# A change to a kernel

A Trainium2 kernel in raw Bass. Each change is traced through the code before it is run; then its result is given, and at the end why.

## The inputs

From the reference program:

~~~python
kernel_name = 'mk_perceiver_d2_seqx_r8_4ee57b'
~~~

The reference program's inputs, by name, type and shape:

~~~text
x: float32 [16, 64, 256]
ctx_512: float32 [16, 128, 64]
L0_xattn_Wq: float32 [2048, 256]
L0_xattn_w_kc_q: float32 [16, 128, 192]
L0_xattn_w_kc_kv: float32 [16, 128, 64]
L0_xattn_W_qr: float32 [16, 192, 64]
L0_xattn_W_kr: float32 [16, 64, 64]
L0_xattn_Wo: float32 [256, 2048]
L0_attn_c_attn_w: float32 [256, 768]
L0_attn_c_attn_b: float32 [768]
L0_attn_c_proj_w: float32 [256, 256]
L0_attn_c_proj_b: float32 [256]
L0_attn_cam_gate: float32 [128]
L0_attn_cam_w0: float32 [1]
L0_attn_cam_w1: float32 [1]
L0_ffn_w_gate: float32 [1024, 256]
L0_ffn_w_up: float32 [1024, 256]
L0_ffn_w_down: float32 [256, 1024]
L0_ffn_ln_weight: float32 [1024]
L1_xattn_Wq: float32 [2048, 256]
L1_xattn_w_kc_q: float32 [16, 128, 192]
L1_xattn_w_kc_kv: float32 [16, 128, 64]
L1_xattn_W_qr: float32 [16, 192, 64]
L1_xattn_W_kr: float32 [16, 64, 64]
L1_xattn_Wo: float32 [256, 2048]
L1_attn_W_Q: float32 [16, 256, 128]
L1_attn_b_Q: float32 [16, 128]
L1_attn_W_K: float32 [16, 256, 128]
L1_attn_b_K: float32 [16, 128]
L1_attn_W_V: float32 [16, 256, 128]
L1_attn_b_V: float32 [16, 128]
L1_attn_W_O: float32 [16, 128, 256]
L1_attn_b_O: float32 [256]
L1_ffn_w_gating: float32 [2, 256, 1024]
L1_ffn_w_linear: float32 [1024, 256]
~~~

## The kernel

This version passes the check below. Parts that the changes do not touch are left out, as marked.

~~~python
from contextlib import ExitStack
import numpy as np
import concourse.bass as bass
from concourse import mybir
ALU = mybir.AluOpType
ACT = mybir.ActivationFunctionType
AX = mybir.AxisListType
F32 = mybir.dt.float32
F16 = mybir.dt.float16
BF16 = mybir.dt.bfloat16
F8 = mybir.dt.float8e4
P = 128
B, S, D = 16, 64, 256
L, DC, DCQ, R, K = 128, 64, 192, 64, 128
H = 16
PAIRS = H // 2
TILES = B * S // P
CC = D // P
TH = TILES // 2
BH = B // 2
# ... lines 21 to 31 left out
def wait(eng, sem, value):
    if isinstance(value, int) and value <= 0:
        return
    eng.wait_ge(sem, value)
# ... lines 36 to 38 left out
def accumulate(nc, out, factors):
    last = len(factors) - 1
    for n, (lhs, rhs) in enumerate(factors):
        mm = nc.tensor.matmul(out, lhs, rhs, start=(n == 0), stop=(n == last))
    return mm
def split_factors(hi, lo, other_hi, other_lo):
    return [(hi, other_hi), (hi, other_lo), (lo, other_hi)]
def normalise_steps(nc, g, tag, first_bank=6, store=None, groups=((0, TH), (TH, TILES))):
    m = g.m
    moments_done, rstd_done = g.sem(f"{tag}_moments"), g.sem(f"{tag}_rstd")
    normed, turned = g.sem(f"{tag}_normed"), g.sem(f"{tag}_turned")
# ... lines 50 to 61 left out
        rows = slice(*groups[q])
# ... lines 63 to 66 left out
        rows = slice(*groups[q])
# ... lines 68 to 118 left out
def rotate_keys_steps(nc, g, own):
# ... lines 120 to 142 left out
    bank = [g.bank[k][:] for k in (6, 7)]
# ... lines 144 to 162 left out
    keys = Fields()
    keys.sync, keys.gpsimd, keys.tensor, keys.scalar, keys.vector = sync, gpsimd, tensor, scalar, vector
# ... lines 165 to 173 left out
def latent_query_steps(nc, g, tag, done, first_bank, products=1):
    m = g.m
    hi_done, lo_done = g.sem(f"{tag}_q_hi"), g.sem(f"{tag}_q_lo")
    HD = P // 2
# ... lines 178 to 183 left out
    def low(dve, n, u, half):
        dve.wait_ge(hi_done, 2 * (2 * n + half) + 2)
        src = g.bank[first_bank + half][:].rearrange("p (b s) -> p b s", b=BH)
        for e in range(2):
            at = (slice(half * BH, (half + 1) * BH), 2 * n + e)
# ... lines 189 to 193 left out
def prepare_attention_weights(nc, g, own):
    m, a = g.m, g.a
    raw = own.enter_context(nc.sbuf_tensor("raw_attn", [P, CC, 3 * D], F32))
# ... lines 197 to 243 left out
        after(nc.gpsimd.tensor_tensor(out=inverse[:], in0=m.ffn_mean[:], in1=minus_one[:], op=ALU.pow))
# ... lines 245 to 253 left out
def cross_project_plain(nc, g):
    m, a = g.m, g.a
    Q2 = DCQ // 2
    with ExitStack() as own:
        def sb(name, shape, dt):
            return own.enter_context(nc.sbuf_tensor(name, shape, dt))
# ... lines 260 to 277 left out
        LOADS = 6
        KEY_GROUPS = {1: (0, 1), PAIRS - 2: (2, 3)}
        prep = prepare_attention_weights(nc, g, own)
        keys = rotate_keys_steps(nc, g, own)
# ... lines 282 to 310 left out
        def _(pe):
# ... lines 312 to 341 left out
            def project(n, u, half):
# ... lines 343 to 346 left out
                factors = []
                for c in range(CC):
                    xs = [x[:, c, half * TH:(half + 1) * TH, :] for x in (m.xt_hi, m.xt_lo)]
# ... lines 350 to 428 left out
def cross_attention(nc, g, tag, ahead=None):
    m = g.m
    HP = PAIRS // 2
    with ExitStack() as own:
        def sb(name, shape, dt):
            return own.enter_context(nc.sbuf_tensor(f"{tag}_{name}", shape, dt))
        probs = [sb(f"probs{u}", [P, PAIRS, L], F32) for u in range(2)]
        probs_t = [sb(f"probs_t{u}", [P, PAIRS, P], F32) for u in range(2)]
        keys = [sb(f"keys{u}", [P, DC], F32) for u in range(2)]
# ... lines 438 to 444 left out
        turned, turn_kept = g.sem(f"{tag}_turned"), g.sem(f"{tag}_turn_kept")
        keys_kept = g.sem(f"{tag}_keys")
        mixed, mix_high, mix_kept = g.sem(f"{tag}_mixed"), g.sem(f"{tag}_mix_high"), g.sem(f"{tag}_mix_kept")
# ... lines 448 to 451 left out
        turn_bank = [g.bank[k][:].rearrange("p (n l) -> p n l", n=HP) for k in (2, 3)]
        mix_bank, out_bank = g.bank[4][:], g.bank[5][:, 0:D]
        mix_view = mix_bank.rearrange("p (n s) -> p n s", n=PAIRS)
# ... lines 455 to 459 left out
        def tile_loop(eng, step, after=lambda i: None):
# ... lines 461 to 470 left out
        def _(pe):
# ... lines 472 to 478 left out
            def score(j, u):
                for q in range(2):
                    wait(pe, exped, 2 * j + q - 3)
                    for n in range(HP):
                        at = 2 * (q * HP + n)
# ... lines 484 to 487 left out
            def mix(b, u):
# ... lines 489 to 495 left out
            def output(t, u, v):
# ... lines 497 to 499 left out
                for n in range(u * HP, (u + 1) * HP):
                    hi, lo = (c[v][:, n, :, :].rearrange("p b s -> p (b s)") for c in (ctx_hi, ctx_lo))
                    factors = split_factors(hi, lo, m.out_hi[:, n, :], m.out_lo[:, n, :])
# ... lines 503 to 549 left out
        def _(pool):
            def step(i, v, head, middle, tail):
                if not head:
                    return
                for u in range(2):
# ... lines 555 to 557 left out
                    for q in range(2):
                        at = slice(q * HP, (q + 1) * HP)
# ... lines 560 to 569 left out
        def _(dve):
            def invert(j, u, q):
                at = slice(q * HP, (q + 1) * HP)
# ... lines 573 to 575 left out
            def step(i, v, head, middle, tail):
                for u in range(2):
                    j, b = 2 * i + u, 2 * i + u - 2
                    for q in range(2):
                        if middle:
                            at = slice(q * HP, (q + 1) * HP)
# ... lines 582 to 586 left out
                    if head:
                        for q in range(2):
                            at = slice(q * HP, (q + 1) * HP)
# ... lines 590 to 611 left out
def self_attention_cam(nc, g, ln):
    m = g.m
    SCALE = 1.0 / float(np.sqrt(D // H))
    with ExitStack() as own:
        def sb(name, shape, dt=F32):
            return own.enter_context(nc.sbuf_tensor(f"sa_{name}", shape, dt))
# ... lines 618 to 621 left out
        probs_t = [sb(f"probs_t{w}", [P, P]) for w in range(2)]
# ... lines 623 to 628 left out
        qk_done, v_done = g.sem("sa_qk_done"), g.sem("sa_v_done")
        qk_kept, v_kept = g.sem("sa_qk_kept"), g.sem("sa_v_kept")
# ... lines 631 to 635 left out
        turned = [g.sem(f"sa_turned{w}") for w in range(2)]
        turn_kept = [g.sem(f"sa_turn_kept{w}") for w in range(2)]
        cam_done, cam_tanh, cam_kept = g.sem("sa_cam_done"), g.sem("sa_cam_tanh"), g.sem("sa_cam_kept")
        mixed, mix_kept = g.sem("sa_mixed"), g.sem("sa_mix_kept")
# ... lines 640 to 642 left out
        v_bank, out_bank = g.bank[1][:, 0:D], g.bank[5][:, 0:D]
        score_bank = [g.bank[2][:, w * P:(w + 1) * P] for w in range(2)]
        turn_bank = [g.bank[3][:, 0:P], g.bank[6][:, 0:P]]
        cam_bank = g.bank[4][:, 0:P]
        mix_bank = g.bank[7][:, 0:D].rearrange("p (c n) -> p c n", c=CC)
# ... lines 648 to 670 left out
        def _(pe):
# ... lines 672 to 675 left out
            def project_qk(i):
                wait(pe, qk_kept, i)
                for k in range(4):
                    factors = []
# ... lines 680 to 684 left out
            def project_v(i):
                wait(pe, v_kept, i)
                factors = []
# ... lines 688 to 737 left out
        def _(act):
# ... lines 739 to 751 left out
            def step(i, u, head, tail, ahead):
# ... lines 753 to 770 left out
                if tail:
                    act.wait_ge(mixed, t + 1)
                    wait(act, out_done, t)
                    nc.scalar.activation(ctx_t[:], mix_bank, ACT.Copy).then_inc(mix_kept, 1)
            tile_loop(act, step)
        @block.vector
        def _(dve):
            dve.wait_ge(g.l0_loaded, 16 * L0_LOADS)
            nc.vector.scalar_tensor_tensor(layer_weight[:], m.cam_w1[:], 0.5, m.cam_w0[:],
                                           ALU.mult, ALU.add).then_inc(weighed, 1)
            dve.wait_ge(weighed, 2)
            nc.vector.tensor_scalar(sig[:], sig[:], 1.0, None, ALU.add).then_inc(weighed, 1)
# ... lines 783 to 786 left out
            def softmax_max(w, t):
# ... lines 788 to 791 left out
                nc.vector.tensor_tensor_reduce(
                    out=masked[w][:], in0=score_bank[w], in1=m.mask[:], scale=-SCALE, scalar=BIG,
                    op0=ALU.add, op1=ALU.min, accum_out=neg_max[w][:]).then_inc(maxed[w], 1)
# ... lines 795 to 800 left out
            def keep_qk(i, u):
                dve.wait_ge(qk_done, i + 1)
                wait(dve, scored[1], i - 1)
                nc.vector.tensor_tensor(qk[u][:], qk_bank, m.qk_bias[:].unsqueeze(2).broadcast_to([P, 4, P]),
                                        ALU.add).then_inc(qk_kept, 1)
            def keep_v(i, u):
                dve.wait_ge(v_done, i + 1)
                wait(dve, mixed, i - 1)
                nc.vector.tensor_tensor(v[u][:], v_bank, m.v_bias[:], ALU.add).then_inc(v_kept, 1)
            def step(i, u, head, tail, ahead):
# ... lines 811 to 833 left out
                if tail:
                    dve.wait_ge(out_done, t + 1)
                    dve.wait_ge(biased, 2)
                    nc.vector.tensor_tensor(m.x[:, t, :], m.x[:, t, :], out_bank,
                                            ALU.add).then_inc(added, 1)
# ... lines 839 to 841 left out
def ternary_ffn(nc, g):
    m = g.m
    FT, TWOS = FFN // P, TILES // 2
    with ExitStack() as own:
        def sb(name, shape, dt=F32):
            return own.enter_context(nc.sbuf_tensor(f"tf_{name}", shape, dt))
# ... lines 848 to 932 left out
        def _(act):
            def keep_x(q):
                act.wait_ge(x_turned, q + 1)
                nc.scalar.activation(x_t[:, :, q * TH:(q + 1) * TH, :], x_bank, ACT.Copy).then_inc(x_kept, 1)
# ... lines 937 to 942 left out
            def keep_h(t):
                act.wait_ge(h_turned, t + 1)
                wait(act, down_done, t - 1)
                nc.scalar.activation(h_t[t % 2][:], h_bank, ACT.Copy).then_inc(h_kept, 1)
# ... lines 947 to 962 left out
        def _(dve):
            def round_rows(q):
# ... lines 965 to 981 left out
                nc.vector.tensor_scalar(x_int[:, rows, :], rounded[:, rows, :], ROUND, QUANT_MAX,
                                        ALU.subtract, ALU.min).then_inc(x_ready, 1)
# ... lines 984 to 990 left out
            def mean_squares(k):
# ... lines 992 to 997 left out
                nc.vector.tensor_scalar(mean_sq[:, rows], mean_sq[:, rows], 1.0 / FFN, RMS_EPS,
                                        ALU.mult, ALU.add).then_inc(mean_done, 1)
            def round_h(k):
# ... lines 1001 to 1023 left out
                nc.vector.tensor_scalar(h_int[u][:], h[u][:], ROUND, QUANT_MAX,
                                        ALU.subtract, ALU.min).then_inc(h_ready, 1)
            def add(t):
                dve.wait_ge(down_done, t + 1)
                nc.vector.scalar_tensor_tensor(m.x[:, t, :], down_bank[t % 2], down_scale[:, t:t + 1],
                                               m.x[:, t, :], ALU.mult, ALU.add).then_inc(added, 1)
# ... lines 1030 to 1056 left out
def cross_project_rotary(nc, g):
    m, a = g.m, g.a
    QUADS, NCH, HALF = PAIRS // 2, 3, DCQ // 2
    UNITS = 2 * QUADS
    ORDER = (0, 2, 1)
    with ExitStack() as own:
        def sb(name, shape, dt=F32):
            return own.enter_context(nc.sbuf_tensor(f"r1_{name}", shape, dt))
# ... lines 1065 to 1071 left out
        turned = [sb(f"turned{r}", [P, 2, TH * P]) for r in range(3)]
        table_a, table_b = sb("table_a", [P, NCH, 2, S]), sb("table_b", [P, NCH, 2, S])
        loaded = g.r1_loaded
        tables, cleared = g.sem("r1_tables"), g.sem("r1_cleared")
# ... lines 1076 to 1086 left out
        LOADS, HD = 6, P // 2
# ... lines 1088 to 1095 left out
        def _(pool):
            for v in range(2):
                nc.gpsimd.memset(fold_outer[v][:], 0.0).then_inc(cleared, 1)
            ln.gpsimd(pool)
            for k in range(STEPS):
                pool.wait_ge(multiplied, 2 * k + 2)
                wait(pool, folded, k - 2)
                nc.gpsimd.tensor_tensor(out=turned[k % 3][:], in0=times_a[k % 2][:], in1=times_b[k % 2][:],
                                        op=ALU.add).then_inc(rotated, 1)
# ... lines 1105 to 1114 left out
        def _(pe):
# ... lines 1116 to 1125 left out
            def multiply_a(quad):
# ... lines 1127 to 1129 left out
                for w in range(2):
                    for c, p0, rows, h, f0 in A_PARTS:
                        at = w * HALF + f0
# ... lines 1133 to 1142 left out
            def big(k, w):
                unit, c = k // NCH, ORDER[k % NCH]
                quad, half = unit // 2, unit % 2
                if quad == 0 and k % NCH == 0 and w == 0:
                    pe.wait_ge(ln.ready, (half + 1) * ln.ready_count // 2)
# ... lines 1148 to 1151 left out
                factors = []
                for q in range(CC):
                    xs = [x[:, q, half * TH:(half + 1) * TH, :] for x in (m.xt_hi, m.xt_lo)]
                    ws = [t[quad % 2][:, q, w, c * P:(c + 1) * P] for t in (big_hi, big_lo)]
                    factors += split_factors(*ws, *xs)
                accumulate(nc, big_bank[index % 3], factors).then_inc(big_done, 1)
# ... lines 1158 to 1199 left out
        def _(act):
            def keep_g(quad, e):
# ... lines 1202 to 1204 left out
                for c in range(CC):
                    nc.scalar.activation(
                        big_hi[quad % 2][:, c, :, e * DCQ:(e + 1) * DCQ].rearrange("p w (h f) -> p w h f", h=2),
                        g_bank[c], ACT.Copy).then_inc(g_hi, 1)
            def keep_a(quad):
# ... lines 1210 to 1212 left out
                if quad < 2:
                    act.wait_ge(cleared, 2)
                nc.scalar.activation(fold_inner[v][:], a_bank[:, :, 1, :], ACT.Copy)
                for c, p0, rows, side in KEPT:
                    e = nc.scalar.activation(fold_outer[v][p0:p0 + rows, :, c // 2, side * DC:(side + 1) * DC],
                                             a_bank[p0:p0 + rows, :, c, :], ACT.Copy)
                e.then_inc(a_kept, 1)
            def keep_o(quad):
                act.wait_ge(o_done, quad + 1)
                nc.scalar.activation(m.out_hi[:, 2 * quad:2 * quad + 2, :], o_bank, ACT.Copy).then_inc(o_high, 1)
            def high(unit, side):
                act.wait_ge(folded, NCH * (unit + 1))
                n, half = 2 * (unit // 2) + side, unit % 2
                src = latent_bank[side][:].rearrange("p (b s) -> p b s", b=BH)
                for e in range(2):
                    nc.scalar.activation(m.q_stack[0:HD, half * BH:(half + 1) * BH, 2 * n + e, :],
                                         src[e * HD:(e + 1) * HD], ACT.Copy).then_inc(q_hi, 1)
# ... lines 1230 to 1249 left out
        def _(dve):
            def keep_g(quad, e):
                n = 2 * quad + e
                at = slice(e * DCQ, (e + 1) * DCQ)
                for c in range(CC):
                    dve.wait_ge(g_hi, CC * n + c + 1)
                    lo, hi = (t[quad % 2][:, c, :, at].rearrange("p w (h f) -> p w h f", h=2)
                              for t in (big_lo, big_hi))
                    ins = nc.vector.tensor_tensor(lo, g_bank[c], hi, ALU.subtract)
                ins.then_inc(g_lo, 1)
            def keep_o(quad):
                dve.wait_ge(o_high, quad + 1)
                pairs = slice(2 * quad, 2 * quad + 2)
                nc.vector.tensor_tensor(m.out_lo[:, pairs, :], o_bank, m.out_hi[:, pairs, :],
                                        ALU.subtract).then_inc(o_kept, 1)
            def rotate(k, w):
# ... lines 1266 to 1269 left out
                src = big_bank[index % 3].rearrange("p (b s) -> p b s", b=BH).unsqueeze(1)\
                    .broadcast_to([P, 2, BH, S])
                nc.vector.tensor_tensor(
                    (times_a, times_b)[w][k % 2][:].rearrange("p t (b s) -> p t b s", b=BH), src,
                    (table_a, table_b)[w][:, c].unsqueeze(2).broadcast_to([P, 2, BH, S]),
                    ALU.mult).then_inc(multiplied, 1)
            def low(unit, side):
                n, half = 2 * (unit // 2) + side, unit % 2
                dve.wait_ge(q_hi, 2 * (2 * unit + side) + 2)
                src = latent_bank[side][:].rearrange("p (b s) -> p b s", b=BH)
                for e in range(2):
                    at = (slice(half * BH, (half + 1) * BH), 2 * n + e)
                    nc.vector.tensor_tensor(m.q_stack[HD:P, at[0], at[1], :], src[e * HD:(e + 1) * HD],
                                            m.q_stack[0:HD, at[0], at[1], :], ALU.subtract).then_inc(q_lo, 1)
# ... lines 1284 to 1320 left out
def split_rotary_high(nc, g, act, n, f, trips):
    m = g.m
    act.wait_ge(g.ra_loaded[f % 2], 16 * trips)
    nc.scalar.activation(m.ra_w_hi[f][:], m.ra_raw[f % 2][:], ACT.Copy).then_inc(g.ra_w_high, 1)
def split_rotary_low(nc, g, pool, n, f):
    m = g.m
    pool.wait_ge(g.ra_w_high, n + 1)
    nc.gpsimd.tensor_tensor(out=m.ra_w_lo[f][:], in0=m.ra_raw[f % 2][:], in1=m.ra_w_hi[f][:],
                            op=ALU.subtract).then_inc(g.ra_split, 1)
# ... lines 1330 to 1341 left out
def self_attention_rotary(nc, g, ln):
    m, a = g.m, g.a
    SCALE = 1.0 / float(np.sqrt(P))
    HD = P // 2
    TP = TH // 2
    with ExitStack() as own:
        def sb(name, shape, dt=F32):
            return own.enter_context(nc.sbuf_tensor(f"ra_{name}", shape, dt))
        raw, bias, v_bias, wo = m.ra_raw, m.ra_bias, m.ra_v_bias, m.ra_wo
        cos, sin, mask, out_bias = m.ra_cos, m.ra_sin, m.ra_mask, m.ra_out_bias
        w_hi, w_lo = m.ra_w_hi, m.ra_w_lo
        direct = [[sb(f"direct{f}{k}", [P, TH, P]) for k in range(2)] for f in range(2)]
        crossed = [sb(f"crossed{k}", [P, TH, P]) for k in range(2)]
# ... lines 1355 to 1361 stand in the diff
        neg_max = [sb(f"neg_max{f}", [P, TH]) for f in range(2)]
        total = [sb(f"total{f}", [P, TH]) for f in range(2)]
        inverse = [sb(f"inverse{f}", [P, TH]) for f in range(2)]
        loaded, bias_loaded, v_bias_loaded, tables = g.ra_loaded, g.ra_bias_loaded, g.ra_v_bias_loaded, g.ra_tables
        biased, w_split, w_high = g.sem("ra_biased"), g.ra_split, g.ra_w_high
        qk_done, v_done, v_kept = g.sem("ra_qk_done"), g.sem("ra_v_done"), g.sem("ra_v_kept")
        crossing, roped = g.sem("ra_crossing"), g.sem("ra_roped")
# ... lines 1369 to 1375 stand in the diff
        summed, added = g.sem("ra_summed"), g.sem("ra_added")
# ... lines 1377 to 1384 stand in the diff
        def unit_loop(eng, step):
            for n in range(4):
                step(n, n % 4, 0, 0)
            with eng.Fori(1, H // 4) as i:
                for f in range(4):
# ... lines 1390 to 1397 left out
        def stages(n):
            if not isinstance(n, int):
# ... lines 1400 to 1402 left out
        def _(sp):
            def load_bias(n):
# ... lines 1405 to 1407 left out
                sp.dma_start(bias[v][:], a["l1_attn_b"][n % H]).then_inc(bias_loaded[v], 16)
            def load_v_bias(n):
                v = n % 2
                sp.wait_ge(v_bias_loaded[v], 16 * (n // 2))
                sp.wait_ge(mix_kept, n - 1)
                sp.dma_start(v_bias[v][:], a["l1_attn_bv"][n % H]).then_inc(v_bias_loaded[v], 16)
# ... lines 1414 to 1418 left out
                if 2 <= n - 2 < UNITS:
                    load_bias(n - 2)
                if 2 <= n - 5 < UNITS:
                    load_v_bias(n - 5)
            for k, name in enumerate(("l1_gate", "l1_up", "l1_down")):
# ... lines 1424 to 1430 stand in the diff
                nc.gpsimd.tensor_tensor(out=m.x[:, rows, :], in0=m.x[:, rows, :],
                                        in1=out_bias[:].unsqueeze(1).broadcast_to([P, TH, D]),
                                        op=ALU.add).then_inc(biased, 1)
            def step(n, f, i, half):
                project, score, mix, out = stages(n)
                e = f % 2
                if project:
                    for k in range(2):
                        pool.wait_ge(crossing, 2 * n + k + 1)
                        nc.gpsimd.tensor_tensor(out=direct[e][k][:], in0=direct[e][k][:],
                                                in1=crossed[k][:], op=ALU.add).then_inc(roped, 1)
                if score:
                    pool.wait_ge(inverted, n)
                    nc.gpsimd.tensor_tensor(out=probs[1 - e][:], in0=probs[1 - e][:],
                                            in1=inverse[1 - e][:].unsqueeze(2).broadcast_to([P, TH, S]),
                                            op=ALU.mult).then_inc(normed, 1)
                if not isinstance(n, int) or n + 2 < UNITS:
                    split_rotary_low(nc, g, pool, n + 2, (f + 2) % 4)
                if isinstance(n, int) and n in (H, UNITS - 4):
                    pool.wait_ge(tables, 64)
                    add_bias(0 if n == H else 1)
                if isinstance(n, int) and n < 4:
                    heads = slice(n * HQ, (n + 1) * HQ)
                    pool.wait_ge(wo_high, n + 1)
                    nc.gpsimd.tensor_tensor(out=wo_lo[:, heads, :], in0=wo[:, heads, :], in1=wo_hi[:, heads, :],
                                            op=ALU.subtract).then_inc(wo_low, 1)
            unit_loop(pool, step)
        @block.tensor
        def _(pe):
            def project_to(n, f, rows, k):
                wait(pe, crossing, 2 * n + k - 1)
                factors = []
                for c in range(CC):
                    xs = [x[:, c, rows, :] for x in (m.xt_hi, m.xt_lo)]
                    factors += split_factors(w_hi[f][:, k, c, :], w_lo[f][:, k, c, :], *xs)
                accumulate(nc, qk_bank[k][:], factors).then_inc(qk_done, 1)
            def output(n, e, half):
                pe.wait_ge(mix_kept, n - 2)
                pe.wait_ge(wo_low, 1 if isinstance(n, int) and n < 4 else 4)
                first, last = (isinstance(n, int) and (n - 3) % H == at for at in (0, H - 1))
# ... lines 1471 to 1473 left out
                head = (n - 3) % H if isinstance(n, int) else n - 3 - half * H
                for q in range(TP):
                    for k in range(2):
                        hi, lo = (z[1 - e][:, 2 * q + k, :] for z in (z_hi, z_lo))
                        factors = split_factors(hi, lo, wo_hi[:, head, :], wo_lo[:, head, :])
                        for j, (lhs, rhs) in enumerate(factors):
                            mm = nc.tensor.matmul(out_bank[q][:, k, :], lhs, rhs,
                                                  start=(first and k == 0 and j == 0),
                                                  stop=(last and j == len(factors) - 1), skip_group_check=True)
                mm.then_inc(summed, 1)
            def step(n, f, i, half):
                project, score, mix, out = stages(n)
                e = f % 2
                rows = slice(half * TH, (half + 1) * TH)
                if isinstance(n, int) and n == H:
                    pe.wait_ge(ln.ready, ln.ready_count)
                if project:
                    pe.wait_ge(w_split, n + 1)
                    project_to(n, f, rows, 0)
                if score:
                    pe.wait_ge(roped, 2 * n)
                    wait(pe, limited, n - 1)
                    for t in range(TH):
                        for b in range(2):
                            at, k = slice(b * S, (b + 1) * S), t % 2
                            mm = nc.tensor.matmul(score_bank[k * HD:(k + 1) * HD, t - k + b, :], direct[1 - e][0][:, t, at],
                                                  direct[1 - e][1][:, t, at], start=True, stop=True)
                    mm.then_inc(scored, 1)
                if project:
                    project_to(n, f, rows, 1)
                if mix:
                    pe.wait_ge(normed, n - 1)
                    wait(pe, turn_kept, n - 2)
                    for q in range(TP):
                        mm = nc.tensor.transpose(turn_bank[:, q * P:(q + 1) * P],
                                                 probs[e][:, 2 * q:2 * q + 2, :].rearrange("p t n -> p (t n)"),
                                                 m.ident[:])
                    mm.then_inc(turned, 1)
                if isinstance(n, int) and n == 2:
                    for k in (2, 3):
                        ln.transpose(pe, k)
                if out:
                    output(n, e, half)
                if project:
                    wait(pe, v_kept, n)
                    for t in range(TH):
                        factors = []
                        for c in range(CC):
                            xs = [x[:, c, half * TH + t, :] for x in (m.xt_hi, m.xt_lo)]
                            factors += split_factors(*xs, w_hi[f][:, 2, c, :], w_lo[f][:, 2, c, :])
                        mm = accumulate(nc, v_bank[:, t, :], factors)
                    mm.then_inc(v_done, 1)
# ... lines 1526 to 1535 stand in the diff
        def _(act):
            def step(n, f, i, half):
                project, score, mix, out = stages(n)
                e = f % 2
                if not isinstance(n, int) or n + 2 < UNITS:
                    wait(act, v_done, n - 1)
                    split_rotary_high(nc, g, act, n + 2, (f + 2) % 4, 2 * i + f // 2 + 2)
# ... lines 1543 to 1554 stand in the diff
                    for t in range(TH):
                        ins = nc.scalar.activation(probs[1 - e][:, t, :], masked[1 - e][:, t, :], ACT.Exp,
                                                   bias=neg_max[1 - e][:, t:t + 1], scale=-1.0,
                                                   accum_out=total[1 - e][:, t:t + 1])
                    ins.then_inc(exped, 1)
                if project:
                    act.wait_ge(v_done, n + 1)
                    wait(act, mixed, n - 3)
                    nc.scalar.activation(v_sb[f][:], v_bank, ACT.Copy).then_inc(v_kept, 1)
                if mix:
# ... lines 1565 to 1571 stand in the diff
                        ln.high(act, k)
                if isinstance(n, int) and n < 4:
                    act.wait_ge(g.ra_wo_loaded, 16)
                    heads = slice(n * HQ, (n + 1) * HQ)
                    nc.scalar.activation(wo_hi[:, heads, :], wo[:, heads, :], ACT.Copy).then_inc(wo_high, 1)
            unit_loop(act, step)
        @block.vector
        def _(dve):
            def rope(n, e, trips, k):
# ... lines 1581 to 1585 left out
                for dst, lo, out_lo, table, rows in (
                        (direct[e][k], 0, 0, cos, P), (crossed[k], HD, 0, sin, HD),
                        (crossed[k], 0, HD, sin, HD)):
                    ins = nc.vector.scalar_tensor_tensor(
                        dst[out_lo:out_lo + rows].rearrange("p t (b s) -> p (t b) s", b=2),
                        src[lo:lo + rows], bias[e][lo:lo + rows, k:k + 1],
                        table[lo:lo + rows].unsqueeze(1).broadcast_to([rows, BH, S]),
                        ALU.add, ALU.mult)
                ins.then_inc(crossing, 1)
            def step(n, f, i, half):
                project, score, mix, out = stages(n)
                e = f % 2
                if project:
                    rope(n, e, 2 * i + f // 2 + 1, 0)
                if score:
                    wait(dve, exped, n - 2)
                    dve.wait_ge(tables, 64)
                    dve.wait_ge(scored, n)
                    nc.vector.scalar_tensor_tensor(masked[1 - e][:], score_bank, -SCALE,
                                                   mask[:, 0:S].unsqueeze(1).broadcast_to([P, TH, S]),
                                                   ALU.mult, ALU.add).then_inc(limited, 1)
                    dve.wait_ge(limited, n)
                    nc.vector.tensor_reduce(neg_max[1 - e][:], masked[1 - e][:], AX.X, ALU.min).then_inc(maxed, 1)
                if project:
                    rope(n, e, 2 * i + f // 2 + 1, 1)
                if isinstance(n, int) and n == 0:
                    ln.statistics(dve, 1)
                if isinstance(n, int) and n == 1:
                    ln.scale(dve, 1)
                if isinstance(n, int) and n >= 3 and (n - 3) % H == H - 1:
                    dve.wait_ge(biased, (n - 3) // H + 1)
                    dve.wait_ge(summed, n - 2)
                    for q in range(TP):
                        at = slice((n - 3) // H * TH + 2 * q, (n - 3) // H * TH + 2 * q + 2)
                        nc.vector.tensor_tensor(m.x[:, at, :], m.x[:, at, :], out_bank[q],
                                                ALU.add).then_inc(added, 1)
                if score:
                    dve.wait_ge(exped, n)
                    wait(dve, normed, n - 2)
# ... lines 1625 to 1632 stand in the diff
                        ln.low(dve, k)
            dve.wait_ge(tables, 64)
            unit_loop(dve, step)
def gated_ffn_fp8(nc, g):
    m, a = g.m, g.a
    FT = FFN // P
    with ExitStack() as own:
        def sb(name, shape, dt=F32):
            return own.enter_context(nc.sbuf_tensor(f"gf_{name}", shape, dt))
# ... lines 1642 to 1655 left out
        def store_x8(turn, k):
            return nc.scalar.activation(x8[:, :, 2 * k:2 * k + 2, :], turn, ACT.Copy, saturate=False)
# ... lines 1658 to 1662 left out
        block = own.enter_context(nc.Block())
# ... lines 1664 to 1681 left out
        def _(pe):
            def step(i, u):
                v = 1 - u
                if has(i, 0):
                    for q in range(2):
                        cols = slice(q * 512, (q + 1) * 512)
                        wait(pe, gate_kept, 2 * (i - 1) + q + 1)
                        accumulate(nc, gate_bank[q], [(x8[:, c, i, :], w8[0][:, c, cols])
                                                      for c in range(CC)]).then_inc(gated, 1)
                        wait(pe, up_kept, 2 * (i - 1) + q + 1)
                        accumulate(nc, up_bank[q], [(x8[:, c, i, :], w8[1][:, c, cols])
                                                    for c in range(CC)]).then_inc(upped, 1)
                if has(i, 3):
                    pe.wait_ge(h_kept, i - 2)
                    wait(pe, down_kept, i - 3)
                    accumulate(nc, down_bank, [(h8[v][:, c, :], w8[2][:, c, :])
# ... lines 1698 to 1710 left out
        def _(act):
            def step(i, u):
                v = 1 - u
                if has(i, 0):
                    for q in range(2):
                        act.wait_ge(upped, 2 * i + q + 1)
                        wait(act, multiplied, 2 * (i - 2) + q + 1)
                        nc.scalar.activation(up[u][:, q, :], up_bank[q], ACT.Copy).then_inc(up_kept, 1)
# ... lines 1719 to 1721 left out
                if has(i, 3):
                    act.wait_ge(down_done, i - 2)
                    wait(act, added, i - 4)
                    nc.scalar.activation(down[v][:], down_bank, ACT.Copy).then_inc(down_kept, 1)
            for k in range(3):
                act.wait_ge(g.gf_loaded, 48)
                nc.scalar.activation(w8[k][:].rearrange("p a b -> p (a b)"), m.gf_raw[:, k, :], ACT.Copy,
# ... lines 1729 to 1732 left out
        def _(dve):
            def step(i, u):
# ... lines 1735 to 1752 left out
                if has(i, 4):
                    dve.wait_ge(down_kept, i - 3)
                    nc.vector.tensor_tensor(m.x[:, i - 4, :], m.x[:, i - 4, :], down[u][:],
                                            ALU.add).then_inc(added, 1)
            ln.vector(dve)
            tile_loop(dve, step)
def build_program(nc, a):
# ... lines 1760 to 1766 stand in the diff
        m.kcos, m.ksin = sb("kcos_sb", [P, DC]), sb("ksin_sb", [P, DC])
        m.ident, m.ident_h = sb("ident_sb", [P, P]), sb("ident_h_sb", [P, P], BF16)
        m.minus_half = sb("minus_half", [P, 1])
        m.kv2 = sb("kv2", [P, B, 2, DC])
        m.kvt_hi, m.kvt_lo = sb("kvt_hi", [P, B, L], F16), sb("kvt_lo", [P, B, L], F16)
        m.all_stats, m.all_moments = sb("all_stats", [P, TILES, 6]), sb("all_moments", [P, TILES, 2])
        m.all_var, m.all_rstd = sb("all_var", [P, TILES]), sb("all_rstd", [P, TILES])
        m.all_xn = sb("all_xn", [P, TILES, D])
        m.wq = [sb(f"wq{u}", [P, 2, D]) for u in range(2)]
        m.wkr = [sb(f"wkr{u}", [R, 2, DC]) for u in range(2)]
        m.wkv = [sb(f"wkv{u}", [P, 2, DC]) for u in range(2)]
        m.wo = [sb(f"wo{u}", [P, 2, D]) for u in range(2)]
# ... lines 1779 to 1785 stand in the diff
            return layer_sems[-1]
        g.sem = sem
        g.fixed = g.sem("fixed")
        g.passed = ctx.enter_context(nc.semaphore("passed"))
        g.r1_loaded = [ctx.enter_context(nc.semaphore(f"r1_loaded{u}")) for u in range(2)]
        g.ra_loaded = [ctx.enter_context(nc.semaphore(f"ra_loaded{v}")) for v in range(2)]
        g.ra_bias_loaded = [ctx.enter_context(nc.semaphore(f"ra_bias_loaded{v}")) for v in range(2)]
        g.ra_v_bias_loaded = [ctx.enter_context(nc.semaphore(f"ra_v_bias_loaded{v}")) for v in range(2)]
        g.ra_tables, g.ra_wo_loaded = (ctx.enter_context(nc.semaphore(f"ra_{n}")) for n in ("tables", "wo_loaded"))
        g.ra_w_high, g.ra_split = (ctx.enter_context(nc.semaphore(f"ra_{n}")) for n in ("w_high", "split"))
        g.gf_loaded = ctx.enter_context(nc.semaphore("gf_loaded"))
        with ExitStack() as layer:
            def lb(name, shape, dt=F32):
                return layer.enter_context(nc.sbuf_tensor(f"l0_{name}", shape, dt))
# ... lines 1800 to 1802 left out
            m.v_bias, m.proj_bias = lb("v_bias", [P, D]), lb("proj_bias", [P, D])
# ... lines 1804 to 1809 left out
            m.q_stack = layer.enter_context(nc.sbuf_tensor("l0_q_stack", [P, B, H, S], F16))
            m.out_hi = layer.enter_context(nc.sbuf_tensor("l0_out_hi", [P, PAIRS, D], F16))
            m.out_lo = layer.enter_context(nc.sbuf_tensor("l0_out_lo", [P, PAIRS, D], F16))
# ... lines 1813 to 1822 left out
        m.ra_bias, m.ra_v_bias = ([sb(f"ra_{n}{v}", [P, w]) for v in range(2)] for n, w in (("bias", 2), ("v_bias", 1)))
        m.ra_cos, m.ra_sin, m.ra_mask = sb("ra_cos", [P, S]), sb("ra_sin", [P, S]), sb("ra_mask", [P, P])
        m.ra_out_bias, m.ra_wo = sb("ra_out_bias", [P, D]), sb("ra_wo", [P, H, D])
        with ExitStack() as layer:
            m.q_stack = layer.enter_context(nc.sbuf_tensor("l1_q_stack", [P, B, H, S], F16))
            m.out_hi = layer.enter_context(nc.sbuf_tensor("l1_out_hi", [P, PAIRS, D], F16))
            m.out_lo = layer.enter_context(nc.sbuf_tensor("l1_out_lo", [P, PAIRS, D], F16))
# ... lines 1830 to 1834 left out
def shape_tables():
# ... lines 1836 to 1838 left out
    half = DC // 2
    block = np.arange(P) // S
# ... lines 1841 to 1843 left out
    ksin[:, :half] *= -1.0
    first = np.arange(2 * DCQ) % (DCQ // 2)
    second = first + DCQ // 2
    q = np.repeat(angles(S, DCQ), 2, axis=1)
    qcos, qsin = (t.astype(np.float32).T for t in (np.cos(q), np.sin(q)))
    qtable_a, qtable_b = (np.stack(t, axis=1).reshape(-1, P, 2, S).transpose(1, 0, 2, 3)
                          for t in ((qcos[first], qsin[second]), (-qsin[first], qcos[second])))
    r = np.concatenate([angles(S, P)] * 2, axis=1).T
# ... lines 1852 to 1854 left out
    causal = np.where(row[None, :] <= (row % S)[:, None], 0.0, 1e30).astype(np.float32)
# ... lines 1856 to 1864 left out
def laid_out(inputs):
# ... lines 1866 to 1868 left out
    put("x", np.asarray(inputs["x"]).reshape(B * S, D))
    put("ctx", np.asarray(inputs["ctx_512"]))
# ... lines 1871 to 1880 left out
    bias = np.asarray(inputs["L0_attn_c_attn_b"])
    put("l0_qk_bias", bias[:2 * D].reshape(4, P).T)
    put("l0_v_bias", bias[2 * D:])
# ... lines 1884 to 1911 left out
def kernel(**inputs):
# ... lines 1913 to 1918 left out
    a["out"] = nc.dram_tensor("out_dram", (B * S, D), F32, kind="ExternalOutput").ap()
# ... lines 1920 to 1922 left out
~~~

## The check

Each version is built for the chip and then run in the instruction-level simulator with its race detector on. The run must end, and the outputs must be finite and agree with the reference within bounds. A version can fail by a data race, a semaphore race, a deadlock, NaN or inf, wrong values, a read of memory that it has not written, or a refusal by the build. The simulator fills memory that was never written with NaN and refuses most reads of bytes that still belong to an earlier tile.

## Change 1, to the kernel above

~~~diff
--- before.py
+++ after.py
@@ -1355,7 +1355,7 @@
         v_sb = [sb(f"v{f}", [P, TH, P]) for f in range(4)]
         masked = [sb(f"masked{f}", [P, TH, S]) for f in range(2)]
         probs = [sb(f"probs{f}", [P, TH, S]) for f in range(2)]
-        probs_t = sb("probs_t", [P, TH, 2, S])
+        probs_t = sb("probs_t", [P, TH, S])
         z_hi = [sb(f"z_hi{f}", [P, TH, P], F16) for f in range(2)]
         z_lo = [sb(f"z_lo{f}", [P, TH, P], F16) for f in range(2)]
         wo_hi, wo_lo = sb("wo_hi", [P, H, D], F16), sb("wo_lo", [P, H, D], F16)
@@ -1369,7 +1369,7 @@
         scored, limited, maxed = g.sem("ra_scored"), g.sem("ra_limited"), g.sem("ra_maxed")
         exped = g.sem("ra_exped")
         inverted, normed = g.sem("ra_inverted"), g.sem("ra_normed")
-        turned, turn_kept, cleared = g.sem("ra_turned"), g.sem("ra_turn_kept"), g.sem("ra_cleared")
+        turned, turn_kept = g.sem("ra_turned"), g.sem("ra_turn_kept")
         mixed, z_high, mix_kept = g.sem("ra_mixed"), g.sem("ra_z_high"), g.sem("ra_mix_kept")
         wo_high, wo_low = g.sem("ra_wo_high"), g.sem("ra_wo_low")
         HQ = H // 4
@@ -1377,8 +1377,9 @@
         qk_bank = [g.bank[0], g.bank[1]]
         v_bank = g.bank[2][:].rearrange("p (t n) -> p t n", t=TH)
         score_bank = g.bank[3][:, 0:TH * S].rearrange("p (t n) -> p t n", t=TH)
-        turn_bank = g.bank[4][:, 0:TH * S]
-        mix_bank = g.bank[5][:]
+        turn_bank = g.bank[3][:, TH * S:2 * TH * S]
+        mix_bank = g.two_banks[:, :, 0:2 * P].rearrange("p q (k b s) -> p q k b s", k=2, b=2)
+        mix_view = g.two_banks[:, :, 0:2 * P]
         out_bank = [g.bank[k][:].rearrange("p (t n) -> p t n", t=2) for k in (6, 7)]
         block = own.enter_context(nc.Block())
         UNITS = 2 * H
@@ -1424,7 +1425,6 @@
                 sp.dma_start(m.gf_raw[:, k, :], a[name]).then_inc(g.gf_loaded, 16)
         @block.gpsimd
         def _(pool):
-            nc.gpsimd.memset(probs_t[:], 0.0).then_inc(cleared, 1)
             ln.rstd(pool, 1)
             def add_bias(half):
                 rows = slice(half * TH, (half + 1) * TH)
@@ -1526,10 +1526,11 @@
                 if mix:
                     pe.wait_ge(turn_kept, n - 1)
                     wait(pe, mix_kept, n - 2)
-                    for t in range(TH):
-                        mm = nc.tensor.matmul(mix_bank[:, t * P:(t + 1) * P], v_sb[(f + 2) % 4][:, t, :],
-                                              probs_t[:, t, :, :].rearrange("p b s -> p (b s)"),
-                                              start=True, stop=True)
+                    for k in range(2):
+                        for q, b in ((0, 0), (1, 1), (0, 1), (1, 0)):
+                            t, keys = 2 * q + k, slice(b * HD, (b + 1) * HD)
+                            mm = nc.tensor.matmul(mix_bank[:, q, k, b, :], v_sb[(f + 2) % 4][keys, t, :],
+                                                  probs_t[keys, t, :], start=True, stop=True)
                     mm.then_inc(mixed, 1)
             unit_loop(pe, step)
         @block.scalar
@@ -1543,12 +1544,8 @@
                 if mix:
                     act.wait_ge(turned, n - 1)
                     wait(act, mixed, n - 2)
-                    if isinstance(n, int) and n == 2:
-                        act.wait_ge(cleared, 1)
-                    for b in range(2):
-                        at = slice(b * HD, (b + 1) * HD)
-                        ins = nc.scalar.activation(probs_t[at, :, b, :], turn_bank[at].rearrange("p (a s) -> p a s", a=TH), ACT.Copy)
-                    ins.then_inc(turn_kept, 1)
+                    nc.scalar.activation(probs_t[:].rearrange("p t s -> p (t s)"), turn_bank,
+                                         ACT.Copy).then_inc(turn_kept, 1)
                 if score:
                     act.wait_ge(maxed, n)
                     wait(act, turned, n - 2)
@@ -1565,7 +1562,7 @@
                     act.wait_ge(mixed, n - 1)
                     wait(act, summed, n - 3)
                     act.wait_ge(v_bias_loaded[e], 16 * (2 * i + f // 2))
-                    nc.scalar.activation(z_hi[e][:].rearrange("p t n -> p (t n)"), mix_bank,
+                    nc.scalar.activation(z_hi[e][:].rearrange("p (q k) n -> p q (k n)", q=2), mix_view,
                                          ACT.Identity, bias=v_bias[e][:]).then_inc(z_high, 1)
                 if isinstance(n, int) and n == 2:
                     for k in (2, 3):
@@ -1625,8 +1622,8 @@
                     nc.vector.reciprocal(inverse[1 - e][:], total[1 - e][:]).then_inc(inverted, 1)
                 if mix:
                     dve.wait_ge(z_high, n - 1)
-                    nc.vector.scalar_tensor_tensor(z_lo[e][:].rearrange("p t n -> p (t n)"), mix_bank,
-                                                   v_bias[e][:], z_hi[e][:].rearrange("p t n -> p (t n)"),
+                    nc.vector.scalar_tensor_tensor(z_lo[e][:].rearrange("p (q k) n -> p q (k n)", q=2), mix_view,
+                                                   v_bias[e][:], z_hi[e][:].rearrange("p (q k) n -> p q (k n)", q=2),
                                                    ALU.add, ALU.subtract).then_inc(mix_kept, 1)
                 if isinstance(n, int) and n == 2:
                     for k in (2, 3):
@@ -1760,7 +1757,10 @@
     with ExitStack() as ctx:
         def sb(name, shape, dt=F32):
             return ctx.enter_context(nc.sbuf_tensor(name, shape, dt))
-        bank = [ctx.enter_context(nc.psum_tensor(f"bank{k}", [P, 512], F32)) for k in range(8)]
+        bank = [ctx.enter_context(nc.psum_tensor(f"bank{k}", [P, 512], F32)) for k in range(4)]
+        two_banks = ctx.enter_context(nc.psum_tensor("bank45", [P, 2, 512], F32))
+        bank += [two_banks[:, k, :] for k in range(2)]
+        bank += [ctx.enter_context(nc.psum_tensor(f"bank{k}", [P, 512], F32)) for k in (6, 7)]
         m = Fields()
         m.x = sb("x_res", [P, TILES, D])
         m.xt_hi, m.xt_lo = sb("xt_hi", [P, CC, TILES, P], F16), sb("xt_lo", [P, CC, TILES, P], F16)
@@ -1779,7 +1779,7 @@
         m.wkcq1 = [sb(f"wkcq1{u}", [P, 2, DCQ]) for u in range(2)]
         m.wqr1 = [sb(f"wqr1{u}", [R, 2, DCQ]) for u in range(2)]
         g = Fields()
-        g.m, g.a, g.bank = m, a, bank
+        g.m, g.a, g.bank, g.two_banks = m, a, bank, two_banks
         layer_sems = []
         def sem(name):
             layer_sems.append(nc.alloc_semaphore(name=name))
~~~

### Trace

1. The diff, hunk by hunk.
- `probs_t` shrinks from [P, TH, 2, S] to [P, TH, S], in SBUF.
- Semaphore `cleared` ("ra_cleared") goes.
- `turn_bank` moves from bank 4 to bank 3, columns `TH * S:2 * TH * S`. `mix_bank` moves from bank 5 to a five-dimensional view of banks 4 and 5, and `mix_view` is added.
- The Pool memset of `probs_t` goes.
- The PE mix becomes eight matmuls of 64 contraction rows instead of four of 128.
- ACT's wait on `cleared` and its two block-diagonal copies become one copy of `turn_bank`.
- `z_hi` and `z_lo` read `mix_view`.
- `bank` is built from four tensors, one two-bank tensor and two tensors. `g.two_banks` is stored.

2. Sizes. TILES = 16·64/128 = 8, so TH = 4 and TP = 2. `TH * S` = 256 fp32, or 1 KiB. `score_bank` is bank 3 columns 0..255 and `turn_bank` is columns 256..511, so the addresses are disjoint but the 2 KiB bank is one. PSUM holds 4 + 2 + 2 = 8 banks, exactly the size the Trainium skill's PSUM page gives. `two_banks[:, k, :]` is [P, 512], and the old slices `g.bank[4][:, 0:P]` and `g.bank[5][:, 0:D]` remain in range.

3. Does the removal of `cleared` leave a hole? The only printed inc is the memset and the only printed wait is `act.wait_ge(cleared, 1)`; both go. The old zeros filled off-diagonal blocks. The new copy writes all 128 partitions × 256 values of `probs_t`, and PE reads only `probs_t[keys, t, :]` after `pe.wait_ge(turn_kept, n - 1)`. Closed by that wait.

4. Are the values still right? Scores go to `score_bank[k * HD:(k + 1) * HD, t - k + b, :]`. For t = 3, k = 1, b = 0 that is partitions 64..127, index 2. So a row is (k, query) and an index is 2q + b. Transposing `probs[e][:, 2 * q:2 * q + 2, :]` gives rows (b, key) and columns q·128 + k·64 + query, which is t·64 + s with t = 2q + k. The flat copy therefore puts tile t, batch b at `probs_t[b*64.., t, :]`. The matmul contracts `v_sb[...][keys, t, :]` (64 × 128) with `probs_t[keys, t, :]` (64 × 64) into [128, 64] at (q, k, b). `mix_view` then runs (k b s) inside q, which matches `"p (q k) n -> p q (k n)"`. The values agree.

5. Do the mix matmuls collide across row tiles? b = 0 uses row tile 0 and b = 1 the tile from partition 64. The sequence of (bank, row) is (4,0), (5,64), (4,64), (5,0), repeated for k = 1. Adjacent matmuls on different row tiles target different banks: (4,0)/(5,64) differ, (5,64)/(4,64) share a row tile, (4,64)/(5,0) differ, and (5,0)/(4,0) share a row tile. Two matmuls of different row tiles in one bank always have another matmul between them on the row tile of one of the two. The Trainium skill's TensorE page says matmuls start and complete in program order, so this order keeps same-bank row tiles apart. Each matmul has `start=True` and its own columns, and none accumulates, so clearing the bank's bits harms no sum.

6. Are the evacuations legal and ordered? `mix_view` spans two banks in one ACT or DVE read; the advanced-details page allows several banks in one instruction. `z_lo` has one PSUM input and SBUF others. ACT waits `mixed` n-1, DVE waits `z_high` n-1, and PE waits `mix_kept` n-2 before rewriting. At n = 5 PE needs 3, which is step 4's `z_lo` (mix starts at n = 2, so step n gives count n-1). Closed.

7. Bank 3 now has three users. Is ACT's copy ordered against PE's scores? In step n PE transposes, ACT copies, and PE then waits `turn_kept` n-1 before the mix. The scores of step n+1 come after that wait in PE's stream. Closed for ACT read against score write.

8. Is DVE's score read ordered against PE's transposes? At n = 5, PE runs `project_to(..., 0)`, then the scores after `roped` 10 and `limited` 4, with `scored` reaching 5. It next runs `project_to(..., 1)`, whose wait is `crossing` 2·5 + 1 - 1 = 10. It then waits `normed` 4 and `turn_kept` 3, and transposes into bank 3.
DVE in step 5 runs `rope(...,0)`, which brings `crossing` to 11, waits `scored` 5, and reads all of `score_bank` for `limited` 5. Only then does it run `rope(...,1)`.

9. Does any of PE's waits imply `limited` 5? `crossing` 10 is the second rope of step 4, before this read. `normed` 4 follows `inverted` 4, at the end of DVE's step 4 at the latest. `turn_kept` 3 belongs to step 4. None needs `limited` 5; PE's wait on that value stands before the scores of step 6. The suspicion does not close: DVE's read of bank 3 columns 0..255 and PE's write of columns 256..511 have no order, over all four quadrants. The same gap exists at n = 2, the first mix: the waits are `crossing` 4, `normed` 1 and no `turn_kept`, while DVE may still be reading for `limited` 2.

10. Can they really meet? At the page rates, three rope instructions of 512 PSUM elements take about 2 µs on DVE before its score read can start. PE meanwhile runs eight small fp32 score matmuls and six fp16 projections of 512 columns, roughly 2 µs as well, and needs only `normed` from the previous unit. The windows lie close enough to overlap, though the exact time is not fixed by the code.

11. ACT is also exposed. `act.wait_ge(turned, n - 1)` releases its read of `turn_bank` without reference to `limited` n, so it may read bank 3 while DVE reads the scores. The PSUM page counts reads by two engines on one bank × quadrant as a collision too, and its rule is to guard by bank and quadrant, not by address. In the earlier layout the turn sat in bank 4 and the scores in bank 3, so no order was needed.

12. Weighing. Shapes, values, row-tile order and the removed clearing all hold. One fault remains: `turn_bank` and `score_bank` share bank 3, and nothing orders DVE's `limited` read before PE's transposes or ACT's copy. It first appears at n = 2 and repeats every unit. Bytes are disjoint, so it surfaces as a bank conflict, not an address overlap, and whether it is reported depends on the detector treating the bank as the unit or on the times overlapping. The forecast is a data race of the bank-conflict kind, with a pass as the alternative.

Verdict before the run: it fails with a data race (chance of passing: 36 in 100).

### Result

The version failed with a data race.

~~~text
PsumBankConflict: PSUM bank conflict (core 0): DVE READ(bank3) and the earlier PE WRITE(bank3) both use PSUM bank 3, partitions 0-31, and nothing orders them: the earlier instruction is PE instruction #2590 and engine DVE is only synchronized with PE instructions through #2582.
Prior Instruction I-6984 :  PE Matmult out=[dt.float32@bank3_set+384:[[512, 128], [1, 128]]] in=[dt.float32@ident_sb_set:[[128, 128], [1, 128]], dt.float32@ra_probs0_set+128:[[256, 128], [1, 128]]] start_tensor_calc=True stop_tensor_calc=True is_transpose=True tile_size=(128, 128) tile_position=(0, 0)  update:S[ra_turned]++1
Current Instruction I-9102 : DVE TensorScalarPtr wait:S[ra_scored]>=2 out=[dt.float32@ra_masked1_set:[[256, 128], [1, 256]]] in=[dt.float32@bank3_set:[[512, 128], [1, 256]], -0.08838834764831843, dt.float32@ra_mask_set:[[128, 128], [0, 4], [1, 64]]] op0=AluOpType.mult reverse0=False op1=AluOpType.add reverse1=False apply_transpose=False is_tensor_scalar_addr=False is_scalar_tensor_tensor=True is_tensor_tensor_scan=False negate_second_output=False  update:S[ra_limited]++1
~~~

## Trying a fix

Steps 8 and 9 found this. PE #2590 is the second transpose at n = 2 (offset 384); DVE, released by `ra_scored` 2, is synchronized only through #2582, eight instructions earlier. PE must wait for `limited` n before transposing; step 11's ACT copy then follows through `turned`.

~~~diff
--- before.py
+++ after.py
@@ -1503,4 +1503,6 @@
                     project_to(n, f, rows, 1)
                 if mix:
+                    if score:
+                        pe.wait_ge(limited, n)
                     pe.wait_ge(normed, n - 1)
                     wait(pe, turn_kept, n - 2)
~~~

DVE's score read now precedes PE's transposes, and ACT's copy follows them. `limited` n needs only `scored` n and the first rope, both fed earlier in PE's step, so no cycle arises. The last mix has no score; the guard avoids waiting there for a count that never comes. The earlier mix already waited for the final score read. The remaining risk is a hidden fault in the row-tiled mix or its two-bank reads. Chance of passing: 86 in 100.

The patched version failed with a data race.

~~~text
PsumBankConflict: PSUM bank conflict (core 0): PE WRITE(bank45) and the earlier PE WRITE(bank45) both use PSUM bank 4, partitions 0-31, and nothing orders them: the earlier instruction is PE instruction #2623 and engine PE is only synchronized with PE instructions through #2590. PSUM collision: two Tensor Engine matmuls from different row tiles (stationary operands at SBUF partitions 0 and 64, tiling mode 64x128) write the same PSUM bank quadrant (partitions 0-127 and 0-127) without ordering. The PE array runs different row tiles of one tiling mode concurrently; on trn2 this is NRT error 1004 (PSUM_COLLISION) at 4 or more fp32 columns per matmul and silently wrong sums at 1-2 columns. Order the two with a semaphore wait, or put them on different banks. (neuron-cc's scheduler fences such pairs, in a pass concourse does not run; Tile serializes the accesses to each PSUM bank.)
[cut]
~~~

### A second try, on top of the first

The first fault is gone; it hid this one, and step 5 had dismissed it. Both writers are PE: #2623 and a later matmul hit bank 4 from row tiles 0 and 64, with PE synchronized only through #2590. The mix stores tile t = 2q + k in bank 4 + q, and both batches of a tile go there: (0,0) reads `keys` from partition 0, (0,1) from 64. Program order with one matmul between is no fence, since row tiles run concurrently. Bank 5 has the same slip with (1,1) and (1,0). The message is cut after its text. A repair here can be a semaphore wait or an explicit drain, or one row tile per bank. Indexing the bank by batch b gives the latter without a wait and keeps the 64-row matmuls; both evacuations must follow the layout, one batch each time.

~~~diff
--- before.py
+++ after.py
@@ -1379,6 +1379,5 @@
         score_bank = g.bank[3][:, 0:TH * S].rearrange("p (t n) -> p t n", t=TH)
         turn_bank = g.bank[3][:, TH * S:2 * TH * S]
-        mix_bank = g.two_banks[:, :, 0:2 * P].rearrange("p q (k b s) -> p q k b s", k=2, b=2)
-        mix_view = g.two_banks[:, :, 0:2 * P]
+        mix_bank = g.two_banks[:, :, 0:TH * S].rearrange("p b (t s) -> p b t s", t=TH)
         out_bank = [g.bank[k][:].rearrange("p (t n) -> p t n", t=2) for k in (6, 7)]
         block = own.enter_context(nc.Block())
@@ -1529,8 +1528,8 @@
                     pe.wait_ge(turn_kept, n - 1)
                     wait(pe, mix_kept, n - 2)
-                    for k in range(2):
-                        for q, b in ((0, 0), (1, 1), (0, 1), (1, 0)):
-                            t, keys = 2 * q + k, slice(b * HD, (b + 1) * HD)
-                            mm = nc.tensor.matmul(mix_bank[:, q, k, b, :], v_sb[(f + 2) % 4][keys, t, :],
+                    for t in range(TH):
+                        for b in range(2):
+                            keys = slice(b * HD, (b + 1) * HD)
+                            mm = nc.tensor.matmul(mix_bank[:, b, t, :], v_sb[(f + 2) % 4][keys, t, :],
                                                   probs_t[keys, t, :], start=True, stop=True)
                     mm.then_inc(mixed, 1)
@@ -1565,6 +1564,8 @@
                     wait(act, summed, n - 3)
                     act.wait_ge(v_bias_loaded[e], 16 * (2 * i + f // 2))
-                    nc.scalar.activation(z_hi[e][:].rearrange("p (q k) n -> p q (k n)", q=2), mix_view,
-                                         ACT.Identity, bias=v_bias[e][:]).then_inc(z_high, 1)
+                    for b in range(2):
+                        ins = nc.scalar.activation(z_hi[e][:, :, b * S:(b + 1) * S], mix_bank[:, b, :, :],
+                                                   ACT.Identity, bias=v_bias[e][:])
+                    ins.then_inc(z_high, 1)
                 if isinstance(n, int) and n == 2:
                     for k in (2, 3):
@@ -1625,7 +1626,10 @@
                 if mix:
                     dve.wait_ge(z_high, n - 1)
-                    nc.vector.scalar_tensor_tensor(z_lo[e][:].rearrange("p (q k) n -> p q (k n)", q=2), mix_view,
-                                                   v_bias[e][:], z_hi[e][:].rearrange("p (q k) n -> p q (k n)", q=2),
-                                                   ALU.add, ALU.subtract).then_inc(mix_kept, 1)
+                    for b in range(2):
+                        at = slice(b * S, (b + 1) * S)
+                        ins = nc.vector.scalar_tensor_tensor(z_lo[e][:, :, at], mix_bank[:, b, :, :],
+                                                             v_bias[e][:], z_hi[e][:, :, at],
+                                                             ALU.add, ALU.subtract)
+                    ins.then_inc(mix_kept, 1)
                 if isinstance(n, int) and n == 2:
                     for k in (2, 3):
~~~

Bank 4 now receives only the row tile at partition 0 and bank 5 only the one at 64, so no pair can collide. Each bank holds 4 × 64 = 256 columns, as before. Each evacuation copies batch b into columns b·64 to b·64 + 63 of every tile, so the values of `z_hi` and `z_lo` stay. The increments on the last of two in-order instructions keep all counts. The remaining risk is another hidden conflict or an unprinted user of the banks. Chance of passing: 85 in 100.

The patched version passed the check.

The pass confirms both parts together: the wait on `limited` was in the second run too, which no longer reported bank 3, and the mix layout was tested only along with it. The patched version was not run on a chip. The patch cures both faults, giving up the overlap of score read and transposes and the single `z_hi` and `z_lo` instructions. The first try's "needs only `scored` n and the first rope" is false: that read also waits `exped` n - 2 and `tables` 64. That try also rests on lines left out: the start of `rope`, and the body of `stages`, which sets `score` and `mix` for the guard.

## Why change 1 failed

Two rules decide the case. The first, in the message and in the Trainium skill's PSUM page, is order by bank and 32-partition quadrant, not by address. Before the change the turn sat in bank 4 and the scores in bank 3, so that pair needed no order. A chip would be harmed if the accesses overlap in time: that page measures a collision between a TensorE write and a VectorE read at disjoint columns, with wrong data.

The second rule concerns two TensorE writes. Different row tiles of one tiling mode that write one bank and quadrant need a wait or an explicit drain between them, or different banks; the PSUM page, too, leaves that order to software. Disjoint columns and `start=True` do not help. Before the change each mix matmul contracted all 128 partitions, with zeros off the diagonal, so the mix had no row tiles to keep apart.

The trace in hindsight. Steps 8 and 9 decided the first fault, and step 9's n = 2 case is the reported pair. Step 5 is false where it says that "this order keeps same-bank row tiles apart": the second run reported such a pair in bank 4. Step 12 is therefore false in "row-tile order" among the things that hold and in "One fault remains".

Step 10 is false in "needs only `normed` from the previous unit": `project_to` also waits `crossing` (4 at n = 2), and the scores wait `roped` 4 and `limited` 1. Its timing is a guess, and the lines of `rope` before its loop are left out. The first result settles step 12's doubt: the detector objects to missing order between two engines on a bank and quadrant, whatever the columns. Step 11's ACT read against the DVE read is sound but was not the pair reported; in the patched version it is ordered, because `turned` now follows `limited`.

To carry over. When a PSUM view moves into another view's bank, list every engine that touches either view and find a wait ordering each cross-engine pair on the same bank and quadrant, even where the columns are disjoint. When a matmul is split into row tiles of one tiling mode that would write the same bank and quadrant, give each row tile its own bank or put a wait or an explicit drain between them; program order on TensorE is not enough.
